# A change to a kernel

A Trainium2 kernel in Tile. Each change is traced through the code before it is run; then its result is given, and at the end why.

## The inputs

From the reference program:

~~~python
kernel_name = 'mk_xattn_seq_d4_seqx_r4_7b808c'
~~~

The reference program's inputs, by name, type and shape:

~~~text
x: float32 [8, 256, 512]
ctx_2048: float32 [8, 256, 512]
mask_1x1xSxS2_fc1: float32 [1, 1, 256, 256]
mask_Bx1xSxS2_ff1: float32 [8, 1, 256, 256]
L0_xattn_Wqkv0: float32 [3072, 256]
L0_xattn_Wqkv1: float32 [3072, 256]
L0_xattn_Winj0: float32 [3072, 256]
L0_xattn_Winj1: float32 [3072, 256]
L0_xattn_Wo: float32 [256, 1024]
L0_xattn_bo: float32 [256]
L0_xattn_r_w_bias: float32 [16, 64]
L1_xattn_ln1_w: float32 [512]
L1_xattn_ln1_b: float32 [512]
L1_xattn_ln2_w: float32 [512]
L1_xattn_ln2_b: float32 [512]
L1_xattn_maa_x: float32 [512]
L1_xattn_maa_w: float32 [512]
L1_xattn_maa_k: float32 [512]
L1_xattn_maa_v: float32 [512]
L1_xattn_maa_r: float32 [512]
L1_xattn_maa_g: float32 [512]
L1_xattn_maa_w1: float32 [512, 160]
L1_xattn_maa_w2: float32 [5, 32, 512]
L1_xattn_time_decay: float32 [512]
L1_xattn_decay_w1: float32 [512, 64]
L1_xattn_decay_w2: float32 [64, 512]
L1_xattn_faaaa: float32 [32, 16, 1]
L1_xattn_Wr: float32 [512, 512]
L1_xattn_Wk: float32 [512, 512]
L1_xattn_Wv: float32 [512, 512]
L1_xattn_Wg: float32 [512, 512]
L1_xattn_Wo: float32 [512, 512]
L1_xattn_gn_w: float32 [512]
L1_xattn_gn_b: float32 [512]
L1_xattn_fmaa_k: float32 [512]
L1_xattn_fmaa_r: float32 [512]
L1_xattn_fWk: float32 [512, 512]
L1_xattn_fWr: float32 [512, 512]
L1_xattn_fWv: float32 [512, 512]
L2_xattn_ln1_s: float32 [512]
L2_xattn_ln1_b: float32 [512]
L2_xattn_w_qkv: float32 [512, 1536]
L2_xattn_b_qkv: float32 [1536]
L2_xattn_w_ao: float32 [512, 512]
L2_xattn_b_ao: float32 [512]
L2_xattn_ln2_s: float32 [512]
L2_xattn_ln2_b: float32 [512]
L2_xattn_w_q: float32 [512, 512]
L2_xattn_b_q: float32 [512]
L2_xattn_w_kv: float32 [512, 1024]
L2_xattn_b_kv: float32 [1024]
L2_xattn_w_co: float32 [512, 512]
L2_xattn_b_co: float32 [512]
L2_xattn_ln3_s: float32 [512]
L2_xattn_ln3_b: float32 [512]
L2_xattn_w1: float32 [512, 2048]
L2_xattn_b1: float32 [2048]
L2_xattn_w2: float32 [2048, 512]
L2_xattn_b2: float32 [512]
L3_xattn_theta_w: float32 [128, 256]
L3_xattn_theta_b: float32 [128]
L3_xattn_phi_w: float32 [128, 256]
L3_xattn_phi_b: float32 [128]
L3_xattn_g_w: float32 [128, 256]
L3_xattn_g_b: float32 [128]
L3_xattn_w_w: float32 [256, 128]
L3_xattn_w_b: float32 [256]
L3_xattn_bn_gamma: float32 [256]
L3_xattn_bn_beta: float32 [256]
L3_xattn_bn_mean: float32 [256]
L3_xattn_bn_var: float32 [256]
~~~

## The kernel

This version passes the check below. Parts that the changes do not touch are left out, as marked.

~~~python
from contextlib import ExitStack
import numpy as np
import concourse.bass as bass
import concourse.tile as tile
from concourse import mybir
from concourse._compat import with_exitstack
from concourse.masks import make_identity
F32 = mybir.dt.float32
AF = mybir.ActivationFunctionType
ALU = mybir.AluOpType
AX = mybir.AxisListType
PSUM = bass.MemoryType.PSUM
P = 128
B, S, D = 8, 256, 512
ST = S // P
CT = D // P
# ... lines 17 to 31 left out
RVEC = [("a_bv", 512), ("a_bo", 512), ("c_bv", 512), ("c_bo", 512), ("b2", 512), ("pg_b", 256)]
NRV = sum(n for _, n in RVEC)
RCOL, _at = {}, 0
for _n, _w in RVEC:
    RCOL[_n] = _at
# ... lines 37 to 39 left out
def ln_stats(g, pool, xb):
    nc = g.nc
    stats = pool.tile([P, ST, 6], F32, tag="ln_stats", name="ln_stats")
    mv = pool.tile([P, ST, 2], F32, tag="ln_mv", name="ln_mv")
    rstd = pool.tile([P, ST], F32, tag="ln_rstd", name="ln_rstd")
    for st in range(ST):
        nc.vector.bn_stats(stats[:, st, :], xb[:, st, :])
        nc.vector.bn_aggr(mv[:, st, :], stats[:, st, :])
    nc.scalar.activation(rstd, mv[:, :, 1], AF.Ln, bias=g.eps)
    nc.scalar.activation(rstd, rstd, AF.Exp, scale=-0.5)
    return mv, rstd
def ln_apply(g, xb, st_, xn):
    mv, rstd = st_
    for st in range(ST):
        g.nc.vector.tensor_scalar(
            xn[:, st, :], xb[:, st, :], mv[:, st, 0:1], rstd[:, st : st + 1],
# ... lines 56 to 65 stand in the diff
                nc.tensor.transpose(
                    tp[:, j, st * P : (st + 1) * P], xn[:, st, ct * P : (ct + 1) * P], g.ident
                )
        for j in range(2):
            ct = 2 * c2 + j
            nc.scalar.activation(
                dst[:, ct, off : off + S], tp[:, j, :], AF.Identity,
# ... lines 73 to 80 stand in the diff
    def put(self, slot, fn):
        self.at.setdefault(slot, []).append(fn)
    def run(self, slot):
        for fn in self.at.pop(slot, ()):
            fn()
    def until(self, slot):
        for at in sorted(k for k in self.at if k <= slot):
            self.run(at)
def stage_l0(g, pools):
    nc, I = g.nc, g.I
    X = {}
    DH, NP, L = 64, 8, D
    wp, wk, sm, ps = pools("l0w", 1), pools("l0", 2), pools("l0s", 4), g.psum("l0p")
    Wqk = {}
    Wv = [wp.tile([P, 4, ST, 512], F32, name=f"wv{h}") for h in range(2)]
# ... lines 96 to 98 left out
        X[b] = wk.tile([P, ST, L], F32, tag="x", name="x", bufs=3)
# ... lines 100 to 115 left out
    qs, ks, vs, avs, sms, pts = {}, {}, {}, {}, {}, {}
    n_ev = 0
    def evac(dst, src):
        nonlocal n_ev
        if n_ev % 2:
            nc.scalar.copy(dst, src)
        else:
            nc.vector.tensor_copy(dst, src)
        n_ev += 1
    def qk(b, pr, t):
        zb, u = X[b], us[b]
        pp = ps.tile([P, L], F32, tag="mm", name="qkp", bufs=3)
# ... lines 128 to 141 left out
    def v(b, half, lt):
        if lt == 0:
            vs[b, half] = wk.tile([P, 4, 512], F32, tag="vT", name="vT", bufs=2)
        zb, u = X[b], us[b]
        m0 = 2 * (lt // 2)
        vp = ps.tile([P, 512], F32, tag="mm", name="vp", bufs=3)
        for i, src in enumerate((zb, u)):
            for k in range(ST):
                nc.tensor.matmul(
                    vp, lhsT=src[:, k, lt * P : (lt + 1) * P], rhs=Wv[half][:, m0 + i, k, :],
                    start=(i == 0 and k == 0), stop=(i == 1 and k == ST - 1),
                )
        evac(vs[b, half][:, lt, :], vp)
# ... lines 155 to 165 left out
            nmax = sm.tile([P, 2], F32, tag="nmax", name="nmax")
            nc.vector.tensor_reduce(nmax, sp, AX.X, ALU.max, negate=True)
            pe = wk.tile([P, 2, L], F32, tag="pe", name="pe", bufs=4)
            ssum = sm.tile([P, 2], F32, tag="ssum", name="ssum")
# ... lines 170 to 174 left out
            rinv = sm.tile([P, 2], F32, tag="rinv", name="rinv")
# ... lines 176 to 182 left out
    def transposes(b, pr, hf):
        pes = sms.pop((b, pr, hf))
        out = []
        for h in range(2):
            pt = wk.tile([P, 4, 2, P], F32, tag="pt", name="pt", bufs=3)
            for j2 in range(2):
                tp = ps.tile([P, 2, 2, P], F32, tag="mm", name="tp", bufs=3)
                for j in range(2):
                    jt = 2 * j2 + j
                    for i in range(2):
                        nc.tensor.transpose(
                            tp[:, j, i, :], pes[i][:, h, jt * P : (jt + 1) * P], g.ident
                        )
                evac(pt[:, 2 * j2 : 2 * j2 + 2], tp)
            out.append(pt)
        pts[b, pr, hf] = out
    def values(b, pr, hf):
        pt = pts.pop((b, pr, hf))
        if hf == 0:
            avs[b, pr, 0] = ps.tile([P, L], F32, tag="av", name="av", bufs=1)
        av = avs[b, pr, 0]
        vT = vs[b, pr // 4]
        ic = slice(hf * 256, hf * 256 + 256)
        for jt in range(4):
            for h in range(2):
                col = (2 * (pr % 4) + h) * DH
                nc.tensor.matmul(
                    av[h * DH : (h + 1) * DH, ic], lhsT=vT[:, jt, col : col + DH],
                    rhs=pt[h][:, jt].rearrange("p i c -> p (i c)"), start=(jt == 0), stop=(jt == 3),
                )
        if hf == 1:
            a = avs[b, pr] = wk.tile([P, L], F32, tag="av_sb", name="av_sb", bufs=8)
            nc.vector.tensor_copy(a, av)
    def out_proj(b, mt):
        zb = X[b]
        op = ps.tile([P, L], F32, tag="mm", name="op", bufs=3)
# ... lines 219 to 229 left out
        mp = ps.tile([P, L], F32, tag="mm", name="mp", bufs=3)
        for k in range(ST):
            nc.tensor.matmul(mp, lhsT=ones, rhs=zb[:, k, :], start=(k == 0), stop=(k == ST - 1))
        sqs[b] = wk.tile([P, ST, L], F32, tag="sq", name="sq", bufs=1)
# ... lines 234 to 238 left out
        vp = ps.tile([P, L], F32, tag="mm", name="vp", bufs=3)
        for k in range(ST):
            nc.tensor.matmul(vp, lhsT=ones, rhs=sqs[b][:, k, :], start=(k == 0), stop=(k == ST - 1))
        rs = wk.tile([P, L], F32, tag="rs", name="rs", bufs=1)
        nc.scalar.activation(rs, vp, AF.Ln, bias=g.eps)
        nc.scalar.activation(rs, rs, AF.Exp, scale=-0.5)
# ... lines 245 to 247 left out
        g.x1[b] = g.dram([P, ST, D], f"x1_{b}")
# ... lines 249 to 251 left out
    fill = Filler()
# ... lines 253 to 270 left out
    every = [(b, pr, hf) for b in range(B) for pr in range(NP) for hf in range(2)]
# ... lines 272 to 278 left out
    for n, at in enumerate(every):
# ... lines 280 to 288 left out
def proj_T(g, ps, w, src, emit):
    for c2 in range(CT // 2):
        pp = ps.tile([P, 2, S], F32, tag="mm", name="proj", bufs=3)
        for j in range(2):
            o = (2 * c2 + j) * P
            for k in range(CT):
                g.nc.tensor.matmul(
                    pp[:, j, :], lhsT=w[:, k, o : o + P], rhs=src[:, k, :],
# ... lines 297 to 314 stand in the diff
    "bones": (P,), "bmean": (P,), "cmean": (P,),
# ... lines 316 to 329 stand in the diff
            if len(shape) == 2:
                v = v.rearrange("p (a b) -> p a b", a=shape[0])
# ... lines 332 to 334 left out
            at += n
            if name in ("maa_w1", "decay_w1"):
                nc.gpsimd.dma_start(out=v, in_=I[name].rearrange("(k p) f -> p k f", p=P))
            elif name != "bfa":
                nc.gpsimd.dma_start(out=v, in_=I[name])
        for ct in range(CT):
# ... lines 341 to 347 stand in the diff
        wk, sm, ps = pools("tm", 2), pools("tms", 2), g.psum("tmp")
        w1, w2, w2g, d1, d2, s0, bones, bmean, cmean, esel, gsel, bfa = self.c.values()
        def xn(name):
# ... lines 351 to 358 stand in the diff
            nc.sync.dma_start(out=x, in_=g.x1[b])
        def norm(b):
            t_["st", b] = ln_stats(g, sm, t_["xi", b])
# ... lines 362 to 370 stand in the diff
            sx = t_["sx", b] = cp.tile([P, CT, S], F32, tag="sx", name="sx")
            nc.vector.tensor_tensor(sx, xs[:, :, 0:S], xa, ALU.subtract)
            xf = t_["xxx", b] = xn("xxx")
            for ct in range(CT):
                nc.vector.scalar_tensor_tensor(
                    xf[:, ct, :], sx[:, ct, :], g.pv("maa_x", ct), xa[:, ct, :], ALU.mult, ALU.add
                )
        def lora(b):
            xf = t_.pop(("xxx", b))
            tp = mm("tp")
# ... lines 381 to 390 left out
        def mixed(b, c2, *fs):
# ... lines 392 to 402 left out
            for (f, maa), mp in zip(fs, mps):
                for ct in (2 * c2, 2 * c2 + 1):
                    nc.vector.scalar_tensor_tensor(
                        t_[maa, b][:, ct, :], mp[:, ct % 2, :], g.pv(maa, ct), sx[:, ct, :],
                        ALU.add, ALU.mult,
                    )
            for f, maa in fs:
                if c2 == 1:
                    y = t_[maa, b]
# ... lines 412 to 418 stand in the diff
            nc.scalar.activation(dt, dp, AF.Tanh)
        def decay2(b):
            dt = t_.pop(("dt", b))
            w = t_["w", b] = new("w")
            for c2 in range(CT // 2):
                wp = mm("wp")
# ... lines 425 to 428 left out
                    )
                for j in range(2):
# ... lines 431 to 437 stand in the diff
                o = (2 * c2 + j) * P
                for k in range(CT):
                    nc.tensor.matmul(
                        pp[:, j, :], lhsT=t_[W, b][:, k, o : o + P], rhs=src[:, k, :],
                        start=(k == 0), stop=(k == CT - 1),
                    )
            return pp
# ... lines 445 to 465 left out
        def head_norm(b, c2):
# ... lines 467 to 469 left out
            sq = t_["sq", b] = wk.tile([P, 2, S], F32, tag="sq", name="sq")
            nc.scalar.activation(sq, yc, AF.Square)
            nc.scalar.copy(y, yc)
        def head_norm2(b, c2):
            sq = t_["sq", b]
            vp = mm("gvar")
            nc.tensor.matmul(vp, lhsT=bmean, rhs=sq, start=True, stop=True)
# ... lines 477 to 493 stand in the diff
                    start=(k == 0), stop=(k == CT - 1),
                )
            return pp
        def out_proj(b, st):
            xb = t_["xo", b]
            op = proj_s(b, "Wo", t_["g", b], st)
            nc.vector.tensor_tensor(xb[:, st, :], xb[:, st, :], op, ALU.add)
# ... lines 501 to 503 left out
            vb = vbs[b, ct, hf] = ps.tile([P, NG, 2, S], F32, tag="vb", name="vb", bufs=1)
# ... lines 505 to 511 left out
        def states(b, ct, hf):
            if hf == 0:
                w4 = w4s[b, ct] = wk.tile([P, 4, S], F32, tag="w4", name="w4")
# ... lines 515 to 519 left out
            w4 = w4s[b, ct]
            kb = t_["k", b][:, ct : ct + 1, 0 : S - 1].to_broadcast([P, 4, S - 1])
            rb = t_["r", b][:, ct : ct + 1, :].to_broadcast([P, 4, S])
            vb = vbs.pop((b, ct, hf)).rearrange("p n j l -> p (n j) l")
            nc.vector.tensor_copy(vb[:, :, 0], s0[:, b, ct, hf])
            for n2 in range(2):
                h = vb[:, 4 * n2 : 4 * n2 + 4, 1:S]
# ... lines 527 to 538 stand in the diff
            if hf == 0:
                yps[b, ct] = ps.tile([P, S], F32, tag="y", name="yp", bufs=1)
# ... lines 541 to 543 left out
            rs2 = rss.pop((b, ct, hf))
# ... lines 545 to 551 left out
            if hf == 1:
                nc.vector.tensor_tensor(
                    t_["y", b, ct // 2][:, ct % 2, :], yp, t_["hv", b][:, ct, :], ALU.add
                )
        def cm_norm(b):
            t_["st", b] = ln_stats(g, sm, t_["xo", b])
# ... lines 558 to 566 stand in the diff
            sx = new("csx", 1)
            nc.gpsimd.tensor_tensor(sx, xs[:, :, 0:S], xa, ALU.subtract)
            for nm in ("fmaa_k", "fmaa_r"):
                y = t_[nm, b] = xn(nm)
                for ct in range(CT):
                    nc.scalar.mul(y[:, ct, :], sx[:, ct, :], g.pv(nm, ct))
                nc.gpsimd.tensor_tensor(y, y, xa, ALU.add)
        def cm_k(b, c2):
# ... lines 575 to 580 left out
        def cm_r(b, st):
            th = t_["th", b, st] = wk.tile([P, D], F32, tag="th", name="th")
            nc.scalar.activation(th, proj_s(b, "fWr", t_["fmaa_r", b], st), AF.Tanh, scale=0.5)
        def cm_v(b, st):
            th, xb = t_.pop(("th", b, st)), t_["xo", b]
            vp = proj_s(b, "fWv", t_["kk", b], st)
            nc.vector.scalar_tensor_tensor(th, th, 1.0, vp, ALU.add, ALU.mult)
            nc.gpsimd.tensor_tensor(xb[:, st, :], xb[:, st, :], th, ALU.add)
# ... lines 589 to 594 stand in the diff
            (1.97, mixed, 0, *wk_), (2.97, mixed, 1, *wk_), (3.97, mixed, 0, *vr_), (4.97, mixed, 1, *vr_),
            (5.97, mixed, 0, *g_), (6.97, mixed, 1, *g_),
# ... lines 597 to 623 stand in the diff
        for n, at in enumerate(every):
            states(*at)
            fill.until(n + 0.95)
            if n:
                gather(*every[n - 1])
            fill.until(n + 0.99)
# ... lines 630 to 794 stand in the diff
        xb = X[b]
# ... lines 796 to 802 stand in the diff
            def emit(c2, pp):
                h = wk.tile([P, 2, S], F32, tag="pe", name="h", bufs=5)
                for j in range(2):
                    nc.scalar.activation(
                        h[:, j, :], pp[:, j, :], AF.Gelu_apprx_tanh,
                        bias=g.pv("b1", 4 * f4 + 2 * c2 + j),
# ... lines 809 to 817 left out
        for st in range(ST):
            nc.vector.tensor_tensor(xb[:, st, :], xb[:, st, :], ops[st], ALU.add)
def stage_l3(g, cp, wk, sm, ps, out):
    nc, X, I = g.nc, g.X, g.I
    thw, pgw, www = g.thw, g.pgw, g.www
# ... lines 823 to 830 left out
    for b in range(B):
        xb = X[b]
        u = wk.tile([P, ST, D], F32, tag="cx", name="u")
        nc.sync.dma_start(out=u, in_=I["ctx"][b].rearrange("(k p) l -> p k l", p=P))
        pg = wk.tile([P, 4, S], F32, tag="q", name="pg")
        for m2 in range(2):
            pp = ps.tile([P, 2, S], F32, tag="mm", name="pgp", bufs=3)
            for j in range(2):
                m = (2 * m2 + j) * P
                for k in range(ST):
                    nc.tensor.matmul(
                        pp[:, j, :], lhsT=u[:, k, m : m + P], rhs=pgw[:, k, :],
                        start=(k == 0), stop=(k == ST - 1),
# ... lines 844 to 850 stand in the diff
            nc.tensor.matmul(
                mp, lhsT=pg[:, m, 0:P], rhs=pg[:, m, P : 2 * P], start=(m == 0), stop=(m == 3)
            )
        mm = wk.tile([P, P], F32, tag="mb", name="mm")
        nc.scalar.mul(mm, mp, 1.0 / D)
        tp = ps.tile([P, D], F32, tag="mm", name="thp", bufs=3)
        for k in range(ST):
            nc.tensor.matmul(tp, lhsT=thw[:, k, :], rhs=xb[:, k, :], start=(k == 0), stop=(k == ST - 1))
        th = wk.tile([P, D], F32, tag="pe", name="th", bufs=5)
        nc.scalar.activation(th, tp, AF.Identity, bias=g.pv("theta_b", 0))
        yp = ps.tile([P, D], F32, tag="mm", name="yp", bufs=3)
# ... lines 862 to 864 left out
        o = wk.tile([P, ST, D], F32, tag="xn", name="o", bufs=2)
        for t in range(ST):
            wp = ps.tile([P, D], F32, tag="mm", name="wyp", bufs=3)
# ... lines 868 to 874 left out
def fused_layers(ctx: ExitStack, tc: tile.TileContext, I, out):
    nc = tc.nc
    g = Ctx()
    g.nc, g.I = nc, I
# ... lines 879 to 885 stand in the diff
    g.pv2 = lambda name: pvec[:, PCOL[name] : PCOL[name] + 2]
    g.ident = gp.tile([P, P], F32, name="ident")
    make_identity(nc, g.ident)
    g.eps = gp.tile([P, 1], F32, name="eps")
    nc.vector.memset(g.eps, EPS)
    g.sh = gp.tile([P, 2, CT, B], F32, name="sh")
    nc.scalar.dma_start(out=g.sh, in_=I["sh"])
    stack = ExitStack()
    def pools(name, bufs):
        return stack.enter_context(tc.tile_pool(name=name, bufs=bufs))
    def psum(name):
        return stack.enter_context(tc.tile_pool(name=name, bufs=2, space=PSUM))
    g.psum = psum
    def weight(pool, src, col=0, name="w"):
        t = pool.tile([P, CT, D], F32, tag="w", name=name)
        nc.sync.dma_start(
            out=t, in_=src.rearrange("(k p) o -> p k o", p=P)[:, :, col : col + D]
        )
        return t
# ... lines 905 to 955 stand in the diff
def host_layout(i):
    f = np.float32
    L0 = {k[9:]: np.asarray(v) for k, v in i.items() if k.startswith("L0_xattn_")}
    L1 = {k[9:]: np.asarray(v) for k, v in i.items() if k.startswith("L1_xattn_")}
    L2 = {k[9:]: np.asarray(v) for k, v in i.items() if k.startswith("L2_xattn_")}
    L3 = {k[9:]: np.asarray(v) for k, v in i.items() if k.startswith("L3_xattn_")}
    x, c = np.asarray(i["x"]), np.asarray(i["ctx_2048"])
    T = lambda a: np.ascontiguousarray(np.asarray(a).T)
# ... lines 964 to 980 left out
    w2 = L1["maa_w2"]
    a["maa_w2p"], a["maa_w2g"] = w2[0:4].reshape(P, D), w2[4]
    a["sh"] = np.ascontiguousarray(c[:, 0:2].reshape(B, 2, CT, P).transpose(3, 1, 2, 0))
    s0 = c[:, 2:18].reshape(B, CT, P, 4, 2, 2).transpose(2, 0, 1, 4, 3, 5)
    a["s0"] = s0.reshape(P, B, CT, 2, 8)
    hs, th = np.arange(P) // 16, np.arange(P) % 8
# ... lines 987 to 997 left out
    pv = {
        "gn_w": L1["gn_w"][vo], "gn_b": L1["gn_b"][vo],
        "bo": L0["bo"], "rwb": L0["r_w_bias"], "faaaa": L1["faaaa"],
        "a_ln_s": L2["ln1_s"], "a_ln_b": L2["ln1_b"], "c_ln_s": L2["ln2_s"], "c_ln_b": L2["ln2_b"],
        "m_ln_s": L2["ln3_s"], "m_ln_b": L2["ln3_b"],
        "a_bq": L2["b_qkv"][0:D], "a_bk": L2["b_qkv"][D : 2 * D],
        "c_bq": L2["b_q"], "c_bk": L2["b_kv"][0:D], "b1": L2["b1"],
    }
    for nm, _ in PVEC:
# ... lines 1007 to 1009 left out
        np.concatenate([pv[nm].reshape(n, P).T for nm, n in PVEC], axis=1)
    )
    rv = {
        "a_bv": L2["b_qkv"][2 * D :], "a_bo": L2["b_ao"], "c_bv": L2["b_kv"][D:], "c_bo": L2["b_co"],
        "b2": L2["b2"], "pg_b": np.concatenate([L3["phi_b"], L3["g_b"]]),
    }
# ... lines 1016 to 1033 left out
~~~

## The check

Each version is built for the chip and then run in the instruction-level simulator with its race detector on. The run must end, and the outputs must be finite and agree with the reference within bounds. A version can fail by a data race, a semaphore race, a deadlock, NaN or inf, wrong values, a read of memory that it has not written, or a refusal by the build. The simulator fills memory that was never written with NaN and refuses most reads of bytes that still belong to an earlier tile. Tile gives a tile its slot at its first write; tiles of one tag take their slots in the order in which the code first writes them, while other ready work may be reordered; a deadlock over slots is found when the kernel is built.

## Change 1, to the kernel above

~~~diff
--- before.py
+++ after.py
@@ -56,10 +56,10 @@
             ALU.subtract, ALU.mult,
         )
     return xn
-def transposed(g, ps, xn, w_col, b_col, dst, off):
+def transposed(g, mm, xn, w_col, b_col, dst, off):
     nc = g.nc
     for c2 in range(CT // 2):
-        tp = ps.tile([P, 2, S], F32, tag="mm", name="ln_tp", bufs=3)
+        tp = mm("ln_tp")
         for j in range(2):
             ct = 2 * c2 + j
             for st in range(ST):
@@ -73,8 +73,10 @@
                 bias=g.pv(b_col, ct), scale=g.pv(w_col, ct),
             )
 def layernorm_T(g, wk, pool, ps, xb, w_col, b_col, dst, off):
+    def mm(name):
+        return ps.tile([P, 2, S], F32, tag="mm", name=name, bufs=3)
     xn = wk.tile([P, ST, D], F32, tag="xn", name="xn", bufs=2)
-    transposed(g, ps, ln_apply(g, xb, ln_stats(g, pool, xb), xn), w_col, b_col, dst, off)
+    transposed(g, mm, ln_apply(g, xb, ln_stats(g, pool, xb), xn), w_col, b_col, dst, off)
 class Filler:
     def __init__(self):
         self.at = {}
@@ -297,18 +299,6 @@
                     start=(k == 0), stop=(k == CT - 1),
                 )
         emit(c2, pp)
-def proj_S(g, ps, w, src, st):
-    pp = ps.tile([P, D], F32, tag="mm", name="projs", bufs=3)
-    for k in range(CT):
-        g.nc.tensor.matmul(
-            pp, lhsT=src[:, k, st * P : (st + 1) * P], rhs=w[:, k, :],
-            start=(k == 0), stop=(k == CT - 1),
-        )
-    return pp
-def shift_diff(g, pool, xs, tag="sx"):
-    sx = pool.tile([P, CT, S], F32, tag=tag, name="sx", bufs=1)
-    g.nc.vector.tensor_tensor(sx, xs[:, :, 0:S], xs[:, :, 1 : S + 1], ALU.subtract)
-    return sx
 MCONST = {
     "maa_w1": (CT, 160), "maa_w2p": (D,), "maa_w2g": (D,), "decay_w1": (CT, 64), "decay_w2": (D,),
     "s0": (B, CT, 2, 8),
@@ -316,14 +306,19 @@
     "esel": (4, P), "gsel": (4, 32),
     "bfa": (CT, P),
 }
-NMC = sum(int(np.prod(s)) for s in MCONST.values())
-class Mixing:
+NMB, NMC = (
+    sum(int(np.prod(s)) for n, s in MCONST.items() if (list(MCONST).index(n) < 5) == first)
+    for first in (True, False)
+)
+class Middle:
     def __init__(self, g, cp):
         nc, I = g.nc, g.I
         self.g, self.cp = g, cp
-        tile_ = cp.tile([P, NMC], F32, tag="consts", name="mconst")
         self.c, at = {}, 0
+        tile_ = cp.tile([P, NMB], F32, tag="constb", name="mconstb")
         for name, shape in MCONST.items():
+            if name == "s0":
+                tile_, at = cp.tile([P, NMC], F32, tag="constc", name="mconstc"), 0
             n = int(np.prod(shape))
             rows = {"maa_w2g": 32, "decay_w2": 64}.get(name, P)
             v = tile_[:rows, at : at + n]
@@ -341,7 +336,7 @@
             nc.vector.tensor_scalar(
                 self.c["bfa"][:, ct, :], self.c["bones"], g.pv("faaaa", ct), None, ALU.mult
             )
-    def run(self, pools):
+    def run(self, wpool, pools):
         g, cp = self.g, self.cp
         nc, I = g.nc, g.I
         HS, NG = 16, 4
@@ -351,8 +346,14 @@
             return wk.tile([P, CT, S], F32, tag="xn", bufs=6, name=name)
         def new(tag, bufs=2):
             return wk.tile([P, CT, S], F32, tag=tag, name=tag, bufs=bufs)
+        ring = []
         def mm(name):
+            if ring:
+                ring.append(ring.pop(0))
+                return ring[-1]
             return ps.tile([P, 2, S], F32, tag="mm", name=name, bufs=3)
+        def flat(bank):
+            return bank.rearrange("p j s -> p (j s)")
         t_ = {}
         def fetch(b, tag, bufs):
             x = t_[tag, b] = wk.tile([P, ST, D], F32, tag=tag, name=tag, bufs=bufs)
@@ -362,9 +363,9 @@
         def normed(b):
             t_["xn", b] = ln_apply(g, t_.pop(("xi", b)), t_.pop(("st", b)), wk.tile([P, ST, D], F32, tag="xn", bufs=6, name="xn"))
         def norm_T(b):
-            xs = t_["xs", b] = cp.tile([P, CT, S + 1], F32, tag="xs", name="xs")
+            xs = t_["xs", b] = cp.tile([P, CT, S + 1], F32, tag="xs", name="xs", bufs=2)
             nc.scalar.copy(xs[:, :, 0:1], g.sh[:, 1, :, b : b + 1])
-            transposed(g, ps, t_.pop(("xn", b)), "ln1_w", "ln1_b", xs, 1)
+            transposed(g, mm, t_.pop(("xn", b)), "ln1_w", "ln1_b", xs, 1)
         def shift(b):
             xs = t_["xs", b]
             xa = xs[:, :, 1 : S + 1]
@@ -412,7 +413,7 @@
                     nc.gpsimd.tensor_tensor(y, y, t_["xs", b][:, :, 1 : S + 1], ALU.add)
         def decay(b):
             xw = t_.pop(("maa_w", b))
-            dp = ps.tile([64, S], F32, tag="mm", name="dp", bufs=3)
+            dp = mm("dp")[:64, 0, :]
             for k in range(CT):
                 nc.tensor.matmul(dp, lhsT=d1[:, k, :], rhs=xw[:, k, :], start=(k == 0), stop=(k == CT - 1))
             dt = t_["dt", b] = wk.tile([64, S], F32, tag="sq", name="dt")
@@ -431,7 +432,7 @@
                     ct = 2 * c2 + j
                     nc.scalar.activation(w[:, ct, :], wp[:, j, :], AF.Exp, bias=g.pv("time_decay", ct))
         def load(b, W):
-            t_[W, b] = g.weight(self.wpool, I["l1" + W + "T"], name=W)
+            t_[W, b] = g.weight(wpool, I["l1" + W + "T"], name=W)
         def proj(b, W, src, c2):
             pp = mm("proj")
             for j in range(2):
@@ -477,17 +478,19 @@
             nc.scalar.activation(sq, vp, AF.Ln, bias=g.eps)
             nc.scalar.activation(sq, sq, AF.Exp, scale=-0.5)
         def gated(b, c2):
-            c = slice(2 * c2, 2 * c2 + 2)
-            g_, sq, y = t_["g", b], t_["sq", b], t_["y", b, c2]
+            sq, y = t_["sq", b], t_["y", b, c2]
             nc.gpsimd.tensor_tensor(y, y, sq, ALU.mult)
             for j in range(2):
                 ct = 2 * c2 + j
                 nc.scalar.activation(
                     y[:, j, :], y[:, j, :], AF.Identity, bias=g.pv("gn_b", ct), scale=g.pv("gn_w", ct)
                 )
-            nc.vector.scalar_tensor_tensor(g_[:, c, :], g_[:, c, :], 0.5, y, ALU.mult, ALU.mult)
+        def gate(b, c2):
+            c = slice(2 * c2, 2 * c2 + 2)
+            g_ = t_["g", b]
+            nc.vector.scalar_tensor_tensor(g_[:, c, :], g_[:, c, :], 0.5, t_["y", b, c2], ALU.mult, ALU.mult)
         def proj_s(b, W, src, st):
-            pp = ps.tile([P, D], F32, tag="mm", name="projs", bufs=3)
+            pp = flat(mm("projs"))
             for k in range(CT):
                 nc.tensor.matmul(
                     pp, lhsT=src[:, k, st * P : (st + 1) * P], rhs=t_[W, b][:, k, :],
@@ -527,12 +530,12 @@
                 nc.vector.tensor_tensor(h, h, kb, ALU.mult)
             rss[b, ct, hf] = []
             for n2 in range(2):
-                a = wk.tile([P, 4, S], F32, tag="a", name="a", bufs=3)
+                a = wk.tile([P, 4, S], F32, tag="a", name="a", bufs=6)
                 nc.vector.tensor_tensor_scan(
                     a.rearrange("p n l -> p (n l)"), w4.rearrange("p n l -> p (n l)"),
                     vb[:, 4 * n2 : 4 * n2 + 4, :].rearrange("p n l -> p (n l)"), 0.0, ALU.mult, ALU.add,
                 )
-                rs = wk.tile([P, 4, S], F32, tag="rs", name="rs", bufs=3)
+                rs = wk.tile([P, 4, S], F32, tag="a", name="rs", bufs=6)
                 nc.gpsimd.tensor_tensor(rs, a, rb, ALU.mult)
                 rss[b, ct, hf].append(rs)
         def gather(b, ct, hf):
@@ -558,9 +561,9 @@
         def cm_normed(b):
             t_["cn", b] = ln_apply(g, t_["xo", b], t_.pop(("st", b)), wk.tile([P, ST, D], F32, tag="xn", bufs=6, name="cn"))
         def cm_norm_T(b):
-            xs = t_["cs", b] = wk.tile([P, CT, S + 1], F32, tag="cs", name="cs", bufs=1)
+            xs = t_["cs", b] = cp.tile([P, CT, S + 1], F32, tag="xs", name="cs", bufs=2)
             nc.scalar.copy(xs[:, :, 0:1], g.sh[:, 0, :, b : b + 1])
-            transposed(g, ps, t_.pop(("cn", b)), "ln2_w", "ln2_b", xs, 1)
+            transposed(g, mm, t_.pop(("cn", b)), "ln2_w", "ln2_b", xs, 1)
         def cm_mix(b):
             xs = t_.pop(("cs", b))
             xa = xs[:, :, 1 : S + 1]
@@ -589,6 +592,162 @@
         def store(b):
             g.x2[b] = g.dram([P, ST, D], f"x2_{b}")
             nc.sync.dma_start(out=g.x2[b], in_=t_.pop(("xo", b)))
+        HD, NH = 32, 4
+        runs = [(pre, b) for pre in ("a_", "c_") for b in range(B)]
+        n_ev = 0
+        def evac(dst, src):
+            nonlocal n_ev
+            if n_ev % 2:
+                nc.vector.tensor_copy(dst, src)
+            else:
+                nc.scalar.copy(dst, src)
+            n_ev += 1
+        def at_fetch(i):
+            pre, b = runs[i]
+            x = t_["axi", i] = wk.tile([P, ST, D], F32, tag="xi", name="axi", bufs=1)
+            nc.sync.dma_start(out=x, in_=(g.x2 if pre == "a_" else g.x3)[b])
+        def at_inputs(i):
+            pre, b = runs[i]
+            if pre == "a_":
+                t_["mk", i], t_["mb", i] = t_["mask"]
+                return
+            enc = t_["src", i] = wk.tile([P, CT, S], F32, tag="kk", name="enc", bufs=1)
+            nc.sync.dma_start(out=enc, in_=I["ctxT"][b].rearrange("(k p) s -> p k s", p=P))
+            mk = t_["mk", i] = wk.tile([P, ST, S], F32, tag="th", name="mk")
+            nc.sync.dma_start(out=mk, in_=I["mask_b"][b].rearrange("(t p) k -> p t k", p=P))
+            mb = t_["mb", i] = wk.tile([P, ST, S], F32, tag="sq", name="mb")
+            nc.gpsimd.tensor_scalar(mb, mk, 10000.0, -10000.0, ALU.mult, ALU.add)
+        def at_norm(i):
+            t_["ast", i] = ln_stats(g, sm, t_["axi", i])
+        def at_normed(i):
+            xn_ = wk.tile([P, ST, D], F32, tag="xn", bufs=6, name="axn")
+            t_["axn", i] = ln_apply(g, t_.pop(("axi", i)), t_.pop(("ast", i)), xn_)
+        def at_norm_T(i):
+            pre, b = runs[i]
+            ln = t_["ln", i] = cp.tile([P, CT, S], F32, tag="xs", name="ln", bufs=2)
+            transposed(g, mm, t_.pop(("axn", i)), pre + "ln_s", pre + "ln_b", ln, 0)
+            if pre == "a_":
+                t_["src", i] = ln
+        def at_q(i, c2):
+            pre, b = runs[i]
+            if c2 == 0:
+                t_["aq", i] = wk.tile([P, CT, S], F32, tag="w", name="aq")
+            pp = proj(0, pre + "wq", t_["ln", i], c2)
+            for j in range(2):
+                ct = 2 * c2 + j
+                nc.vector.tensor_scalar(
+                    t_["aq", i][:, ct, :], pp[:, j, :], g.pv(pre + "bq", ct), 1.0 / HD ** 0.5,
+                    ALU.add, ALU.mult,
+                )
+        def at_k(i, c2):
+            pre, b = runs[i]
+            if c2 == 0:
+                t_["ak", i] = wk.tile([P, CT, S], F32, tag="k", name="ak")
+            pp = proj(0, pre + "wk", t_["src", i], c2)
+            for j in range(2):
+                ct = 2 * c2 + j
+                nc.scalar.activation(
+                    t_["ak", i][:, ct, :], pp[:, j, :], AF.Identity, bias=g.pv(pre + "bk", ct)
+                )
+        def at_v(i, st):
+            pre, b = runs[i]
+            if st == 0:
+                t_["av", i] = wk.tile([P, ST, D], F32, tag="v", name="av")
+            vp = proj_s(0, pre + "wv", t_["src", i], st)
+            nc.vector.tensor_tensor(t_["av", i][:, st, :], vp, g.rv[pre + "bv"], ALU.add)
+        def at_residual(i):
+            pre, b = runs[i]
+            x = t_["axo", i] = new(("hv", "csx")[i % 2], 1).rearrange("p c s -> p (c s)").rearrange(
+                "p (t d) -> p t d", t=ST
+            )
+            nc.sync.dma_start(out=x, in_=(g.x2 if pre == "a_" else g.x3)[b])
+            for st in range(ST):
+                nc.gpsimd.tensor_tensor(x[:, st, :], x[:, st, :], g.rv[pre + "bo"], ALU.add)
+        def at_out(i, st):
+            pre, b = runs[i]
+            x = t_["axo", i]
+            op = proj_s(0, pre + "wo", t_["cx", i], st)
+            nc.vector.tensor_tensor(x[:, st, :], x[:, st, :], op, ALU.add)
+        def at_store(i):
+            pre, b = runs[i]
+            to = g.x3 if pre == "a_" else g.x4
+            to[b] = g.dram([P, ST, D], f"x{pre}{b}")
+            nc.sync.dma_start(out=to[b], in_=t_.pop(("axo", i)))
+        def at_load(W, src, col):
+            t_[W, 0] = g.weight(wpool, I[src], col, W)
+        def at_consts():
+            late = cp.tile([P, NMB], F32, tag="constb", name="lconstb")
+            mk, mb = (late[:, j * D : (j + 1) * D].rearrange("p (t s) -> p t s", t=ST) for j in range(2))
+            nc.scalar.dma_start(out=mk, in_=I["mask_f"].rearrange("(t p) k -> p t k", p=P))
+            nc.gpsimd.tensor_scalar(mb, mk, 10000.0, -10000.0, ALU.mult, ALU.add)
+            t_["mask"] = mk, mb
+            nc.scalar.dma_start(out=late[:, 2 * D : 4 * D], in_=I["rvec"][0 : 2 * D].partition_broadcast(P))
+            g.rv["a_bv"], g.rv["a_bo"] = late[:, 2 * D : 3 * D], late[:, 3 * D : 4 * D]
+        def at_consts2():
+            late = cp.tile([P, NMC], F32, tag="constc", name="lconstc")
+            nc.scalar.dma_start(out=late[:, 0 : NRV - 2 * D], in_=I["rvec"][2 * D :].partition_broadcast(P))
+            for name, n in RVEC[2:]:
+                c = RCOL[name] - 2 * D
+                g.rv[name] = late[:, c : c + n]
+        def scores(i, ct):
+            pes = t_["pe", i, ct] = []
+            sps = [mm("sp") for _ in range(NH)]
+            for qt in range(ST):
+                for h in range(NH):
+                    r = slice(h * HD, (h + 1) * HD)
+                    nc.tensor.matmul(
+                        sps[h][:, qt, :], lhsT=t_["aq", i][r, ct, qt * P : (qt + 1) * P],
+                        rhs=t_["ak", i][r, ct, :], start=True, stop=True,
+                    )
+            for h2 in range(NH // 2):
+                pe = wk.tile([P, 2 * ST, S], F32, tag="a", name="pe", bufs=6)
+                pes.append(pe)
+                for h in range(2):
+                    nc.vector.tensor_tensor(
+                        pe[:, ST * h : ST * h + ST, :], sps[2 * h2 + h], t_["mk", i], ALU.mult
+                    )
+            for pe in pes:
+                pe4 = pe.rearrange("p (h t) s -> p h (t s)", h=2)
+                b4 = t_["mb", i].rearrange("p t s -> p (t s)").unsqueeze(1).to_broadcast([P, 2, ST * S])
+                nc.gpsimd.tensor_tensor(pe4, pe4, b4, ALU.add)
+                nmax = sm.tile([P, 2 * ST], F32, tag="nmax", name="nmax", bufs=4)
+                nc.vector.tensor_reduce(nmax, pe, AX.X, ALU.max, negate=True)
+                ssum = sm.tile([P, 2 * ST], F32, tag="ssum", name="ssum", bufs=4)
+                for r in range(2 * ST):
+                    nc.scalar.activation(
+                        pe[:, r, :], pe[:, r, :], AF.Exp, bias=nmax[:, r : r + 1],
+                        accum_out=ssum[:, r : r + 1],
+                    )
+                rinv = sm.tile([P, 2 * ST], F32, tag="rinv", name="rinv", bufs=4)
+                nc.vector.reciprocal(rinv, ssum)
+                for r in range(2 * ST):
+                    nc.gpsimd.tensor_scalar(
+                        pe[:, r, :], pe[:, r, :], rinv[:, r : r + 1], 1.0, ALU.mult, ALU.mult
+                    )
+        def transposes(i, ct, h2):
+            pe = t_["pe", i, ct][h2]
+            pt = t_["pt", i, ct, h2] = wk.tile([P, 2, ST, S], F32, tag=("r", "w4")[h2], name="pt")
+            for h in range(2):
+                tp = mm("tp")
+                for kt in range(ST):
+                    for qt in range(ST):
+                        nc.tensor.transpose(
+                            tp[:, kt, qt * P : (qt + 1) * P], pe[:, ST * h + qt, kt * P : (kt + 1) * P], g.ident
+                        )
+                evac(pt[:, h], tp)
+        def values(i, ct):
+            pts = [t_.pop(("pt", i, ct, h2)) for h2 in range(2)]
+            if ct == 0:
+                t_["cx", i] = wk.tile([P, CT, S], F32, tag="g", name="cx")
+            cx = mm("cp")[:, 0, :]
+            for kt in range(ST):
+                for h in range(NH):
+                    col = (NH * ct + h) * HD
+                    nc.tensor.matmul(
+                        cx[h * HD : (h + 1) * HD, :], lhsT=t_["av", i][:, kt, col : col + HD],
+                        rhs=pts[h // 2][:, h % 2, kt, :], start=(kt == 0), stop=(kt == ST - 1),
+                    )
+            evac(t_["cx", i][:, ct, :], cx)
         wk_, vr_, g_ = ((0, "maa_w"), (1, "maa_k")), ((2, "maa_v"), (3, "maa_r")), ((4, "maa_g"),)
         steps = [
             (-3.9, fetch, "xi", 1), (-1, norm), (-0.4, normed), (0.2, norm_T), (0.5, shift), (1.1, lora),
@@ -597,27 +756,58 @@
             (4.2, decay), (4.1, kvrg, "k", 0), (5.2, decay2), (5.1, kvrg, "k", 1),
             (5.5, kvrg, "v", 0), (6.1, kvrg, "v", 1), (6.3, kvrg, "r", 0), (7.1, kvrg, "r", 1),
             (8.5, kvrg, "g", 0), (10.3, kvrg, "g", 1), (10.7, bonus),
-            (13.4, head_norm, 0), (14.3, head_norm2, 0), (14.9, gated, 0),
-            (15, fetch, "xo", 2), (17.2, head_norm, 1), (18.05, head_norm2, 1), (18.6, gated, 1),
-            (19.5, out_proj, 0), (19.8, out_proj, 1), (21, cm_norm), (21.6, cm_normed), (21.9, cm_norm_T), (22, cm_mix),
-            (23.4, cm_k, 0), (24.3, cm_k, 1), (23.7, cm_r, 0), (26.2, cm_r, 1), (27.2, cm_v, 0), (28.5, cm_v, 1),
-            (29.6, store),
+            (13.4, head_norm, 0), (14.3, head_norm2, 0), (14.9, gated, 0), (15.8, gate, 0),
+            (15, fetch, "xo", 2), (17.2, head_norm, 1), (18.05, head_norm2, 1), (18.6, gated, 1), (19.1, gate, 1),
+        ]
+        after = [
+            ((19.5, 19.5, 23.4), out_proj, 0), ((19.8, 19.8, 23.6), out_proj, 1),
+            ((21, 21, 25), cm_norm), ((21.6, 21.6, 25.6), cm_normed), ((21.9, 21.9, 25.9), cm_norm_T),
+            ((22, 22, 26), cm_mix),
+            ((23.4, 25.4, 28.4), cm_k, 0), ((24.3, 25.6, 28.6), cm_k, 1),
+            ((23.7, 27.4, 30.4), cm_r, 0), ((26.2, 27.6, 30.6), cm_r, 1),
+            ((27.2, 29.4, 32.4), cm_v, 0), ((28.5, 29.6, 32.6), cm_v, 1), ((29.6, 30.6, 33.6), store),
         ]
         fill = Filler()
         for b in range(B):
             for at, fn, *args in steps:
                 fill.put(8 * (b - 1) + at, lambda b=b, fn=fn, args=args: fn(b, *args))
-        spans = sorted(
-            (8 * (b - 1) + lo, 8 * (b - 1) + hi, b, W)
-            for b in range(B)
-            for W, lo, hi in (
-                ("Wk", 4.1, 5.1), ("Wv", 5.5, 6.1), ("Wr", 6.3, 7.1), ("Wg", 8.5, 10.3), ("Wo", 19.5, 19.8),
-                ("fWk", 23.4, 24.3), ("fWr", 23.7, 26.2), ("fWv", 27.2, 28.5),
-            )
-        )
-        for i, (lo, hi, b, W) in enumerate(spans):
-            at = spans[i - 5][1] + 0.25 if i >= 5 else -9
-            fill.put(at, lambda b=b, W=W: load(b, W))
+            for at, fn, *args in after:
+                fill.put(8 * (b - 1) + at[max(0, b - B + 3)], lambda b=b, fn=fn, args=args: fn(b, *args))
+        A0 = 8 * B
+        for i in range(len(runs)):
+            for at, fn, *args in (
+                (-5.1, at_fetch), (-4.9, at_inputs), (-4.4, at_norm), (-3.9, at_normed), (-3.4, at_norm_T),
+                (-2.9, at_q, 0), (-1.9, at_q, 1), (-1.8, at_k, 0), (-0.9, at_k, 1),
+                (0.1, at_v, 0), (0.2, at_v, 1), (4, at_residual), (5.1, at_out, 0), (7.1, at_out, 1), (7.6, at_store),
+            ):
+                fill.put(A0 + CT * i + at, lambda i=i, fn=fn, args=args: fn(i, *args))
+        fill.put(58, at_consts)
+        fill.put(70, at_consts2)
+        uses = [
+            ("Wk", 4.1, 5.1), ("Wv", 5.5, 6.1), ("Wr", 6.3, 7.1), ("Wg", 8.5, 10.3), ("Wo", (19.5, 19.5, 23.4), (19.8, 19.8, 23.6)),
+            ("fWk", (23.4, 25.4, 28.4), (24.3, 25.6, 28.6)), ("fWr", (23.7, 27.4, 30.4), (26.2, 27.6, 30.6)),
+            ("fWv", (27.2, 29.4, 32.4), (28.5, 29.6, 32.6)),
+        ]
+        spans = []
+        for b in range(B):
+            for W, *at in uses:
+                lo, hi = (8 * (b - 1) + (t[max(0, b - B + 3)] if isinstance(t, tuple) else t) for t in at)
+                spans.append((lo, hi, lambda b=b, W=W: load(b, W)))
+        for pre, i, q, kv, o in (("a_", 0, "w_qkv", "w_qkv", "w_ao"), ("c_", B, "w_q", "w_kv", "w_co")):
+            c = D if q == kv else 0
+            for W, lo, hi, src, col in (
+                ("wq", -2.9, -1.9, q, 0), ("wk", -1.8, -0.9, kv, c), ("wv", 0.1, 0.2, kv, c + D), ("wo", 5.1, 7.1, o, 0)
+            ):
+                lo, hi = A0 + CT * i + lo, A0 + CT * (i + B - 1) + hi
+                spans.append((lo, hi, lambda W=pre + W, src=src, col=col: at_load(W, src, col)))
+        spans.sort(key=lambda x: x[0])
+        free = [-9.0] * 5
+        for lo, hi, fn in spans:
+            free.sort()
+            at = free.pop(0)
+            assert at < lo, (at, lo)
+            fill.put(at + 0.01, fn)
+            free.append(hi)
         every = [(b, ct, hf) for b in range(B) for ct in range(CT) for hf in range(2)]
         fill.until(-0.001)
         spread(*every[0])
@@ -630,165 +820,24 @@
             if n + 1 < len(every):
                 spread(*every[n + 1])
         gather(*every[-1])
-        fill.until(99)
-def stage_attention(g, wk, sm):
-    nc, X, I = g.nc, g.X, g.I
-    HD, NH = 32, 4
-    ps = g.psum("atp")
-    runs = [(pre, b) for pre in ("a_", "c_") for b in range(B)]
-    t_ = {}
-    n_ev = 0
-    def evac(dst, src):
-        nonlocal n_ev
-        if n_ev % 2:
-            nc.vector.tensor_copy(dst, src)
-        else:
-            nc.scalar.copy(dst, src)
-        n_ev += 1
-    def mm(name):
-        return ps.tile([P, 2, S], F32, tag="mm", name=name, bufs=3)
-    def fetch(i):
-        pre, b = runs[i]
-        if pre == "a_":
-            t_["mk", i], t_["mb", i] = g.mk, g.mb
-            return
-        enc = t_["src", i] = g.cp.tile([P, CT, S], F32, tag="xs", name="enc")
-        nc.sync.dma_start(out=enc, in_=I["ctxT"][b].rearrange("(k p) s -> p k s", p=P))
-        mk = t_["mk", i] = wk.tile([P, 1, ST, S], F32, tag="mk", name="mk")
-        nc.sync.dma_start(out=mk[:, 0], in_=I["mask_b"][b].rearrange("(t p) k -> p t k", p=P))
-        mb = t_["mb", i] = wk.tile([P, 1, ST, S], F32, tag="mb", name="mb")
-        nc.gpsimd.tensor_scalar(mb, mk, 10000.0, -10000.0, ALU.mult, ALU.add)
-    def norm(i):
-        pre, b = runs[i]
-        ln = t_["ln", i] = wk.tile([P, CT, S], F32, tag="xs", name="ln")
-        layernorm_T(g, wk, sm, ps, X[b], pre + "ln_s", pre + "ln_b", ln, 0)
-        for st in range(ST):
-            nc.gpsimd.tensor_tensor(X[b][:, st, :], X[b][:, st, :], g.rv(pre + "bo"), ALU.add)
-        if pre == "a_":
-            t_["src", i] = ln
-    def proj(i, w, src, c2):
-        pp = mm("proj")
-        for j in range(2):
-            o = (2 * c2 + j) * P
-            for k in range(CT):
-                nc.tensor.matmul(
-                    pp[:, j, :], lhsT=w[:, k, o : o + P], rhs=src[:, k, :],
-                    start=(k == 0), stop=(k == CT - 1),
-                )
-        return pp
-    def q(i, c2):
-        pre, b = runs[i]
-        if c2 == 0:
-            t_["q", i] = wk.tile([P, CT, S], F32, tag="q", name="q")
-        pp = proj(i, g.w[pre + "wq"], t_["ln", i], c2)
-        for j in range(2):
-            ct = 2 * c2 + j
-            nc.vector.tensor_scalar(
-                t_["q", i][:, ct, :], pp[:, j, :], g.pv(pre + "bq", ct), 1.0 / HD ** 0.5,
-                ALU.add, ALU.mult,
-            )
-    def k_(i, c2):
-        pre, b = runs[i]
-        if c2 == 0:
-            t_["k", i] = g.cp.tile([P, CT, S], F32, tag="sx", name="k")
-        pp = proj(i, g.w[pre + "wk"], t_["src", i], c2)
-        for j in range(2):
-            ct = 2 * c2 + j
-            nc.scalar.activation(
-                t_["k", i][:, ct, :], pp[:, j, :], AF.Identity, bias=g.pv(pre + "bk", ct)
-            )
-    def v(i, st):
-        pre, b = runs[i]
-        if st == 0:
-            t_["v", i] = wk.tile([P, ST, D], F32, tag="v", name="v", bufs=1)
-        vp = proj_S(g, ps, g.w[pre + "wv"], t_["src", i], st)
-        nc.vector.tensor_tensor(t_["v", i][:, st, :], vp, g.rv(pre + "bv"), ALU.add)
-    def out(i, st):
-        pre, b = runs[i]
-        op = proj_S(g, ps, g.w[pre + "wo"], t_["cx", i], st)
-        nc.vector.tensor_tensor(X[b][:, st, :], X[b][:, st, :], op, ALU.add)
-    def scores(i, ct):
-        sp = ps.tile([P, NH, ST, S], F32, tag="s", name="sp", bufs=1)
-        for qt in range(ST):
-            for h in range(NH):
-                r = slice(h * HD, (h + 1) * HD)
-                nc.tensor.matmul(
-                    sp[:, h, qt, :], lhsT=t_["q", i][r, ct, qt * P : (qt + 1) * P],
-                    rhs=t_["k", i][r, ct, :], start=True, stop=True,
-                )
-        pes = t_["pe", i, ct] = [
-            wk.tile([P, NH, S], F32, tag="pe", name="pe", bufs=5) for _ in range(ST)
-        ]
-        for qt, pe in enumerate(pes):
-            m4 = t_["mk", i][:, :, qt, :].to_broadcast([P, NH, S])
-            nc.vector.tensor_tensor(pe, sp[:, :, qt, :], m4, ALU.mult)
-        for qt, pe in enumerate(pes):
-            b4 = t_["mb", i][:, :, qt, :].to_broadcast([P, NH, S])
-            nc.gpsimd.tensor_tensor(pe, pe, b4, ALU.add)
-            nmax = sm.tile([P, NH], F32, tag="nmax", name="nmax", bufs=4)
-            nc.vector.tensor_reduce(nmax, pe, AX.X, ALU.max, negate=True)
-            ssum = sm.tile([P, NH], F32, tag="ssum", name="ssum", bufs=4)
-            for h in range(NH):
-                nc.scalar.activation(
-                    pe[:, h, :], pe[:, h, :], AF.Exp, bias=nmax[:, h : h + 1],
-                    accum_out=ssum[:, h : h + 1],
-                )
-            rinv = sm.tile([P, NH], F32, tag="rinv", name="rinv", bufs=4)
-            nc.vector.reciprocal(rinv, ssum)
-            for h in range(NH):
-                nc.gpsimd.tensor_scalar(
-                    pe[:, h, :], pe[:, h, :], rinv[:, h : h + 1], 1.0, ALU.mult, ALU.mult
-                )
-    def transposes(i, ct, h2):
-        if h2 == 0:
-            t_["pt", i, ct] = wk.tile([P, NH, ST, S], F32, tag="pt", name="pt", bufs=2)
-        pes, pt = t_["pe", i, ct], t_["pt", i, ct]
-        for h in (2 * h2, 2 * h2 + 1):
-            tp = ps.tile([P, ST, S], F32, tag="mm", name="tp", bufs=3)
-            for kt in range(ST):
-                for qt in range(ST):
-                    nc.tensor.transpose(
-                        tp[:, kt, qt * P : (qt + 1) * P], pes[qt][:, h, kt * P : (kt + 1) * P], g.ident
-                    )
-            evac(pt[:, h], tp)
-    def values(i, ct):
-        pt = t_.pop(("pt", i, ct))
-        if ct == 0:
-            t_["cx", i] = wk.tile([P, CT, S], F32, tag="cx", name="cx")
-        cp = ps.tile([P, S], F32, tag="av", name="cp", bufs=1)
-        for kt in range(ST):
-            for h in range(NH):
-                col = (NH * ct + h) * HD
-                nc.tensor.matmul(
-                    cp[h * HD : (h + 1) * HD, :], lhsT=t_["v", i][:, kt, col : col + HD],
-                    rhs=pt[:, h, kt, :], start=(kt == 0), stop=(kt == ST - 1),
-                )
-        evac(t_["cx", i][:, ct, :], cp)
-    fill = Filler()
-    for i in range(len(runs)):
-        s = CT * i
-        for at, fn, args in (
-            (-4, norm, ()), (-3, q, (0,)), (-2, q, (1,)), (-2, k_, (0,)), (-1, k_, (1,)),
-            (0, v, (0,)), (0, v, (1,)), (5, out, (0,)), (7, out, (1,)),
-        ):
-            fill.put(s + at, lambda i=i, fn=fn, args=args: fn(i, *args))
-        fill.put(s - 5, lambda i=i: fetch(i))
-    every = [(i, ct) for i in range(len(runs)) for ct in range(CT)]
-    for s in range(-10, 0):
-        fill.run(s / 2)
-    scores(*every[0])
-    for n, at in enumerate(every):
-        if n + 1 < len(every):
-            scores(*every[n + 1])
-        if n:
-            values(*every[n - 1])
-        fill.run(n)
-        transposes(*at, 0)
-        fill.run(n + 0.5)
-        transposes(*at, 1)
-    values(*every[-1])
-    for s in sorted(fill.at):
-        fill.run(s)
+        big = ps.tile([P, NG, 2, S], F32, tag="vb", name="ring4", bufs=1)
+        banks = [big[:, n] for n in range(NG)]
+        banks += [ps.tile([P, 2, S], F32, tag="mm", name="ring1", bufs=3) for _ in range(3)]
+        banks.append(ps.tile([P, 2, S], F32, tag="y", name="ring1y", bufs=1))
+        ring.extend(banks)
+        every = [(i, ct) for i in range(len(runs)) for ct in range(CT)]
+        scores(*every[0])
+        for n, at in enumerate(every):
+            if n + 1 < len(every):
+                scores(*every[n + 1])
+            if n:
+                values(*every[n - 1])
+            fill.until(A0 + n + 0.3)
+            transposes(*at, 0)
+            fill.until(A0 + n + 0.99)
+            transposes(*at, 1)
+        values(*every[-1])
+        fill.until(999)
 def stage_mlp(g, wk, sm, ps):
     nc, X = g.nc, g.X
     for b in range(B):
@@ -796,7 +845,7 @@
         ln = wk.tile([P, CT, S], F32, tag="xs", name="ln")
         layernorm_T(g, wk, sm, ps, xb, "m_ln_s", "m_ln_b", ln, 0)
         for st in range(ST):
-            nc.gpsimd.tensor_tensor(xb[:, st, :], xb[:, st, :], g.rv("b2"), ALU.add)
+            nc.gpsimd.tensor_tensor(xb[:, st, :], xb[:, st, :], g.rv["b2"], ALU.add)
         ops = [ps.tile([P, D], F32, tag="s", name=f"mo{st}") for st in range(ST)]
         for f4 in range(4):
             w1, w2 = g.w[f"w1_{f4}"], g.w[f"w2_{f4}"]
@@ -844,7 +893,7 @@
                     )
             nc.vector.tensor_tensor(
                 pg[:, 2 * m2 : 2 * m2 + 2, :], pp,
-                g.rv("pg_b").unsqueeze(1).to_broadcast([P, 2, S]), ALU.add,
+                g.rv["pg_b"].unsqueeze(1).to_broadcast([P, 2, S]), ALU.add,
             )
         mp = ps.tile([P, P], F32, tag="mm", name="mp", bufs=3)
         for m in range(4):
@@ -879,7 +928,8 @@
     gp = ctx.enter_context(tc.tile_pool(name="glob", bufs=1))
     dp = ctx.enter_context(tc.tile_pool(name="dram", bufs=1, space=bass.MemoryType.DRAM))
     g.dram = lambda shape, name: dp.tile(shape, F32, name=name)
-    g.x1, g.x2 = {}, {}
+    g.rv = {}
+    g.x1, g.x2, g.x3, g.x4 = {}, {}, {}, {}
     pvec = gp.tile([P, NPV], F32, name="pvec")
     nc.scalar.dma_start(out=pvec, in_=I["pvec"])
     g.pv = lambda name, i: pvec[:, PCOL[name] + i : PCOL[name] + i + 1]
@@ -905,51 +955,30 @@
     g.weight = weight
     cp = ctx.enter_context(tc.tile_pool(name="const", bufs=1))
     g.cp = cp
-    mixing = Mixing(g, cp)
+    middle = Middle(g, cp)
     with stack, tc.manual_schedule(engines={mybir.EngineType.PE}):
         stage_l0(g, pools)
-    wpool = mixing.wpool = ctx.enter_context(tc.tile_pool(name="weights", bufs=5))
+    wpool = ctx.enter_context(tc.tile_pool(name="weights", bufs=5))
     with stack, tc.manual_schedule(engines={mybir.EngineType.PE}):
-        mixing.run(pools)
+        middle.run(wpool, pools)
+    xp = ctx.enter_context(tc.tile_pool(name="resident", bufs=1))
+    X = g.X = [xp.tile([P, ST, D], F32, name=f"X{b}") for b in range(B)]
+    wk = ctx.enter_context(tc.tile_pool(name="wk", bufs=2))
+    sm = ctx.enter_context(tc.tile_pool(name="sm", bufs=2))
     wpool2 = ctx.enter_context(tc.tile_pool(name="weights2", bufs=3))
     g.w = {}
-    def load(name, src, col=0, pool=None):
-        g.w[name] = weight(pool or wpool, src, col, name)
-    load("a_wq", I["w_qkv"], 0)
-    load("a_wk", I["w_qkv"], D)
-    load("a_wv", I["w_qkv"], 2 * D)
-    xp = ctx.enter_context(tc.tile_pool(name="resident", bufs=1))
-    X = g.X = [xp.tile([P, ST, D], F32, name=f"X{b}") for b in range(B)]
     for b in range(B):
-        nc.sync.dma_start(out=X[b], in_=g.x2[b])
-        if b == 1:
-            load("a_wo", I["w_ao"])
-    load("c_wq", I["w_q"])
-    load("c_wk", I["w_kv"], 0, wpool2)
-    load("c_wv", I["w_kv"], D, wpool2)
-    load("c_wo", I["w_co"], 0, wpool2)
-    wk = ctx.enter_context(tc.tile_pool(name="wk", bufs=2))
-    sm = ctx.enter_context(tc.tile_pool(name="sm", bufs=2))
-    late = cp.tile([P, NRV + 4 * S + 2 * S], F32, tag="consts", name="lconst")
-    rvec = late[:, 0:NRV]
-    nc.scalar.dma_start(out=rvec, in_=I["rvec"].partition_broadcast(P))
-    g.rv = lambda name: rvec[:, RCOL[name] : RCOL[name] + dict(RVEC)[name]]
-    g.mk = late[:, NRV : NRV + 2 * S].rearrange("p (a t s) -> p a t s", a=1, t=ST)
-    nc.scalar.dma_start(out=g.mk[:, 0], in_=I["mask_f"].rearrange("(t p) k -> p t k", p=P))
-    g.mb = late[:, NRV + 2 * S : NRV + 4 * S].rearrange("p (a t s) -> p a t s", a=1, t=ST)
-    nc.gpsimd.tensor_scalar(g.mb, g.mk, 10000.0, -10000.0, ALU.mult, ALU.add)
-    g.pgw = late[:, NRV + 4 * S :].rearrange("p (t s) -> p t s", t=ST)
+        nc.sync.dma_start(out=X[b], in_=g.x4[b])
+        if b < 4:
+            g.w[f"w1_{b}"] = weight(wpool if b < 3 else wpool2, I["w1"], b * D, f"w1_{b}")
+            g.w[f"w2_{b}"] = weight(wpool if b < 2 else wpool2, I["w2"][b * D : (b + 1) * D, :], 0, f"w2_{b}")
+    g.pgw = sm.tile([P, ST, S], F32, name="pgw")
     nc.scalar.dma_start(out=g.pgw, in_=I["pgwT"].rearrange("(k p) o -> p k o", p=P))
     thw = cp.tile([P, S], F32, tag="t4", name="thw")
     g.thw = thw.rearrange("p (t s) -> p t s", t=ST)
     nc.scalar.dma_start(out=g.thw, in_=I["thwT"].rearrange("(k p) o -> p k o", p=P))
     g.www = cp.tile([P, S], F32, tag="tg", name="www")
     nc.scalar.dma_start(out=g.www, in_=I["wwT"])
-    with stack, tc.manual_schedule(engines={mybir.EngineType.PE}):
-        stage_attention(g, wk, sm)
-    for f4 in range(4):
-        load(f"w1_{f4}", I["w1"], f4 * D, wpool if f4 < 3 else wpool2)
-        load(f"w2_{f4}", I["w2"][f4 * D : (f4 + 1) * D, :], 0, wpool if f4 < 2 else wpool2)
     ps = ctx.enter_context(tc.tile_pool(name="ps", bufs=2, space=PSUM))
     stage_mlp(g, wk, sm, ps)
     stage_l3(g, sm, wk, sm, ps, out)
~~~

### Trace

1. Hunks in order.
- `transposed`: takes an `mm` callable instead of `ps`; `layernorm_T` makes one from its `ps`.
- `proj_S` and `shift_diff`: removed.
- Constants: one tile `consts` becomes `constb` (NMB) and `constc` (NMC).
- `Middle.run`: takes `wpool`; `mm` can serve from a `ring` list.
- `xs`: `bufs=2`, now shared with `cs` and `ln`.
- `dp` and `projs` go through `mm`; `gate` is split from `gated`; `a` and `rs` share one tag with 6 slots.
- Attention moves into `run`, reusing tags xi, kk, th, sq, xn, xs, w, k, v, hv, csx, a, r, w4, g.
- `steps` and `after`: late batches get shifted positions. Weight spans get a five-slot planner.
- The ring takes vb (4 banks), mm (3) and y (1).
- `stage_attention` is removed; MLP weights, X loads and `pgw` move; `rv` becomes a dict.

2. Constants. NMB = 640+512+512+256+512 = 2432 columns. NMC = 512+3·128+512+128+512 = 2048. The sum is 4480. `lconstb` needs 4D = 2048 columns and `lconstc` needs 2816−1024 = 1792, so both fit. Does `at_consts` at 58 overwrite live constants? For b=7 (base 48) the last user of the first five is `mixed` at 54.97. `at_consts2` at 70 follows `head_norm2` at 66.05, the last `bmean` user. The mask is set at 58, before `at_inputs(0)` at 59.1. `rv["a_bv"]` is first read at 64.1 and the c_ entries from 96.1 on.

3. Ring and banks. vb is 4·2·256·4 = 8 KiB, four banks; mm is three and y is one, total 8. Could a bank be handed out while its reader is not yet emitted? `scores` takes four and emits their four DVE reads in the same call; projections and transposes read in the same call too. Heads h=0..3 use different PE row tiles, and the Trainium skill's PSUM page forbids two row tiles writing one bank at once; each head has its own `sps[h]`. `values` writes partitions 32h, a separate quadrant each, so its `start=(kt == 0)` clears only that quadrant's bits. GpSimd touches only SBUF.

4. Shapes. `pe` is [P,4,S], indexed ST·h+qt. `transposes` reads `pe[:, ST * h + qt, ...]` and writes pt[:, h] as [P, kt, S]. `values` reads `pts[h // 2][:, h % 2, kt, :]`. The layouts agree. `nmax`, `ssum` and `rinv` have 4 columns, one per row r.

5. Order of DRAM data. x2[7] is stored at 48+33.6 = 81.6, and `at_fetch(7)` is at 64+28−5.1 = 86.9. x2[6] is stored at 70.6 and fetched at 82.9. x3[0] is stored at 71.6 and fetched at 90.9. x4 is complete by 131.6, inside `fill.until(999)`.

6. Weight slots. a_wq runs 61.1–90.1, a_wk 62.2–91.1, a_wv 64.1–92.2 and a_wo 69.1–99.1. From 69.1 on these hold four of five slots. The rest go through the remaining slot: fWv(6) 69.4–69.6, Wo(7) 71.4–71.6, fWk(7) 76.4–76.6, fWr(7) 78.4–78.6, fWv(7) 80.4–80.6. No overlap appears, so `assert at < lo` holds there. This is why `out_proj(7)` sits at 23.4 and 23.6 rather than 19.5.

7. Tag `a`: `states(n)` allocates a, rs, a, rs while the two rs of n−1 are held, six at most. In attention, pe(n) and pe(n+1) hold four. Tag `xs`: around 73.9 ln(3) and cs(7) are live, two slots. Tag `kk`: enc(i+1) is emitted at 64+4i−0.9, before `at_v(i)`, and must wait. The PE's first need of it is `at_k(i+1,0)` at 64+4i+2.2, after `at_v(i,1)` at +0.2, so no circle forms.

8. Tag `csx`, one slot: axo(1) holds it from 72 to its store at 75.6, and `cm_mix(7)` comes at 74. The first PE instruction needing `cm_mix(7)` is `cm_k` at 76.4, and `at_out(1,1)` is at 75.1. The wait ends.

9. Tag `g`: `wk.tile([P, CT, S], F32, tag="g", name="cx")`. Who holds it around 69? The allocation of t_["g", b] is in left-out lines. `wk` has `pools("tm", 2)` and `new` defaults to `bufs=2`. The `cx` line gives no `bufs`, so it takes the pool's 2.
- g(7), projected at 56.5, is read by `proj_s(b, "Wo", t_["g", b], st)` at 71.4 and 71.6.
- cx(0) is first written by `values(0,0)` in iteration n=1 and read by `at_out(0,1)` at 71.1.
- cx(1) is first written by `values(1,0)` in iteration n=5.

At n=5 all three are live. With two slots, the `evac` of `values(1,0)` must wait for 71.1 or 71.6, both in iteration n=7.

10. Does the PE reach n=7 without that evac? The PE runs in written order under `manual_schedule`. Call the bank of `values(1,0)` X. After X come:
- fills to 69.3: `at_out(0,0)` and `at_q(2,0)`, 2 banks;
- `transposes(5)`, 4 banks;
- n=6, `scores(7)`, 4 banks.

X plus 6 is 7 banks. The first bank of `scores(7)` is the eighth, and its second is X again. That matmul must wait for X to be read by the evac. The evac waits for a `g` slot. The slot waits for `at_out(0,1)` or `out_proj(7,1)`, behind that matmul on the PE. The circle is closed. Reordering on ACT or DVE does not help, since the evac has no slot and the PE order is fixed.

11. Before the shift, `out_proj(7)` at 67.5 and 67.8 would have freed g(7) before n=5. In the steady state cx(i) and cx(i+1) fit two slots, as cx(i+2) starts at 4i+9 against a release at 4i+7.1. The trouble is this one crossover.

12. Remaining places. MLP weights take exactly five `wpool` and three `wpool2` slots. `pgw` adds 2 KiB per slot in `sm`, while attention's tags `mk`, `v` and `pt` leave `wk`. The second `xs` slot adds 4128 bytes during `stage_l0`, whose total cannot be formed here.

13. Weighing: data, masks, banks and weight slots close. The expected failure is a slot deadlock at tag `g`, with `scores(7)` waiting on the ring bank held by cx(1)'s evac. It is certain if the tag has two slots, which the printed defaults indicate. Forecast: a deadlock found when the kernel is built.

Verdict before the run: it deadlocks (chance of passing: 27 in 100).

### Result

The version deadlocked.

~~~text
DeadlockException: Deadlock detected!
Tile hv_16526 (needed by I-16527, InstDMACopy from kernel.py::663) is waiting for a slot of tag 'hv' (without tag= or offset=, a tile's tag is its name) of pool 'tm' (bufs=1); all of that tag's slots are held by hv_15678.
Tile axi_16789 (needed by I-16790, InstDMACopy from kernel.py::608) is waiting for a slot of tag 'xi' of pool 'tm' (bufs=1); all of that tag's slots are held by axi_16363.
Tile cx_15773 (needed by I-15782, InstTensorCopy from kernel.py::603) is waiting for a slot of tag 'g' of pool 'tm' (bufs=2); all of that tag's slots are held by cx_15348, g_14699.
Tile fWk_16033 (needed by I-16034, InstDMACopy from kernel.py::951) is waiting for a slot of tag 'w' of pool 'weights' (bufs=5); all of that tag's slots are held by Wo_15822, a_wk_14793, a_wo_15405, a_wq_14697, a_wv_14806.
If the tiles on a line above must be live at the same time, raise bufs= for their tag or give some of them another tag.
  line 1059, in kernel: with tile.TileContext(nc) as tc:
~~~

## Trying a fix

Steps 9 and 10 found it: cx_15773 waits for tag 'g' (bufs=2), held by cx_15348, cx(0), and g_14699, g(7). The repair must supply a third home. Tag `sx` has the same shape and is idle after `mixed` at 54.97; the other lines' waits are likely consequences.

~~~diff
--- before.py
+++ after.py
@@ -739,5 +739,5 @@
             pts = [t_.pop(("pt", i, ct, h2)) for h2 in range(2)]
             if ct == 0:
-                t_["cx", i] = wk.tile([P, CT, S], F32, tag="g", name="cx")
+                t_["cx", i] = (wk, cp)[i % 2].tile([P, CT, S], F32, tag=("g", "sx")[i % 2], name="cx")
             cx = mm("cp")[:, 0, :]
             for kt in range(ST):
~~~

cx(1) starts at 69 in `sx`, and cx(3) follows at 77, after `at_out(1, 1)` at 75.1. In `g`, cx(0) sits beside g(7), and cx(2) comes at 73, after 71.1 and 71.6. No byte is added. The risk is a fault that the deadlock hid: a crossover in another tag, or SBUF space in the later pools. The printed lifetimes of xs, csx, hv, xn, w, k and v show no further circle. Chance of passing: 84 in 100.

The patched version passed the check.

The pass confirms that giving the odd `cx` tiles the slot of `sx`, and leaving the even ones the two slots of `g`, ends the ring of waits, with no second fault that the check finds behind it. That `sx` is idle after 54.97 rests partly on left-out lines, and the pass bears it out; the patched version was not run on a chip. The patch cures the fault and gives up no part of the change, only slack: odd `cx` tiles share one slot. A third home is not what "must" be supplied: moving batch 7's `out_proj`, with its `Wo` span, back to 19.5 and 19.8 should also free its g in time.

## Why change 1 failed

The setup fixes the deciding rule: a tile gets its slot at its first write, and the PE, under `manual_schedule`, runs in written order. A slot whose release needs a later PE instruction can then block an earlier one through the ring. Before the change, `stage_attention` began after `mixing.run(pools)`, and its `cx` had the tag `cx`, so no `cx` competed for a slot with a `g` of the earlier stage.

On a chip. The build stops while the instructions are being ordered, so no program exists and nothing reaches a chip.

The trace in hindsight. The forecast was right. Step 9 decided it: three tiles of tag `g` live at n=5 with two slots. Its slot count came from the printed defaults; the message settles it with `bufs=2`.

Step 10 is false in "X plus 6 is 7 banks" and "The first bank of `scores(7)` is the eighth": it omits `cm_v` of batch 6 at 69.4 and 69.6, which step 6 had listed as a span. After X come two fills, two transpose banks, these two, and the first bank of the second transpose half, which is the eighth; the next one returns to X. So step 13's "`scores(7)` waiting on the ring bank" names a later instruction than the blocked one. The circle stands.

Step 6's "This is why `out_proj(7)` sits at 23.4 and 23.6 rather than 19.5" is not borne out either. At 67.5 to 67.8 the five slots would hold a_wq, a_wk, a_wv, fWr(6) and Wo(7), and a_wo starts only at 69.1.

To carry over. When a stage takes over a tag whose earlier tiles are still in use, or a consumer of such a tile is moved later, list every tile of that tag live at the crossover against its slots. Then count PSUM ring banks in the PE's written order, including every filler.
